# A change to a kernel

A Trainium2 kernel in raw Bass for eight cores. Each change is traced through the code before it is run; then its result is given, and at the end why.

## The inputs

From the reference program:

~~~python
kernel_name = 'mk_vit_tower_d1_tok_img768_r4_8f8e4e'
~~~

The reference program's inputs, by name, type and shape, before any split over the cores:

~~~text
x: float32 [64, 3, 224, 224]
L0_tok_W: float32 [192, 768]
L0_tok_b: float32 [192]
L0_attn_qkv_w: float32 [576, 192]
L0_attn_proj_w: float32 [192, 192]
L0_attn_proj_b: float32 [192]
L0_attn_rpe_w: float32 [16, 8]
L0_ffn_w_fc_sh: float32 [192, 192]
L0_ffn_w_proj_sh: float32 [192, 192]
L0_ffn_w1: float32 [8, 192, 192]
L0_ffn_w2: float32 [8, 192, 192]
L0_ffn_router_w: float32 [8, 192]
L0_ffn_balance_bias: float32 [8]
~~~

## The kernel

This version passes the check below. Parts that the changes do not touch are left out, as marked.

~~~python
import numpy as np
import concourse.bass as bass
from concourse import mybir
from concourse.alu_op_type import AluOpType as ALU
from contextlib import ExitStack
CORES = 8
IMAGES, CHANNELS, SIDE = 64, 3, 224
GRID = 14
PATCH = SIDE // GRID
TOKENS = GRID * GRID
C = 192
HEADS = 12
HD = C // HEADS
EXPERTS = 8
EPS = 1e-5
PAIRS = IMAGES // 2 // CORES
HALF = TOKENS // 2
TILES = 4
PT = 2 * TOKENS
# ... lines 20 to 23 left out
SLOT = 32
GROUPS = HEADS // 4
NEAR = 3
VD = C + HEADS * NEAR
HID = (EXPERTS + 1) * C
HT = (HID + 127) // 128
# ... lines 30 to 33 left out
UNITS = 2 * HEADS // 2
OGROUPS = 2 * GROUPS
PROB_BUFS = 2
SPREAD_BUFS = 4
WARMERS = 3
COPIES = 128 // EXPERTS
EARLY_GATES = 2
ALL_UNITS = PAIRS * UNITS
HEADS_IN_ALL = 2 * ALL_UNITS
SCORES, PROBT = 4, 4
# ... lines 44 to 50 stand in the diff
GATED_AT = {9: (0, 1), 10: (2, 3), 11: (4, 5), 12: (6, 7), 13: (8,), 14: (9, 10), 15: (11,)}
VECTOR_TILES = ((), (), (), (3, 5, 7, 9, 10, 11))
PASS_TILES = ((0, 1, 2, 3, 4), (5, 6, 7, 8), (9, 10, 11, 12, 13))
CHUNKS_AT = {(11, 0): ((0, 0, 0),), (12, 0): ((0, 0, 1),), (13, 0): ((0, 1, 0),), (13, 1): ((0, 1, 1),),
             (14, 0): ((1, 0, 0), (1, 0, 1)), (14, 1): ((1, 1, 0),), (15, 0): ((1, 1, 1),),
             (16, 0): ((2, 0, 0), (2, 0, 1)), (16, 1): ((2, 1, 0),), (17, 0): ((2, 1, 1),)}
# ... lines 57 to 60 left out
SLOTS = PAIRS * UNITS + 18
# ... lines 62 to 67 left out
def buckets():
    alpha, beta, gamma = 1.9, 3.8, 15.2
    at = np.stack(np.meshgrid(np.arange(GRID), np.arange(GRID), indexing="ij"), -1).reshape(-1, 2).astype(np.float64)
    far = np.round(np.sqrt(((at[:, None] - at[None]) ** 2).sum(-1)))
    log = np.minimum(np.round(alpha + np.log(np.maximum(far, 1e-09) / alpha) / np.log(gamma / alpha) * (beta - alpha)), beta)
    b = np.where(far <= alpha, np.round(far).astype(np.int64), log.astype(np.int64))
    return b - b.min()
def window(half, bucket):
    b = buckets()[half * HALF:(half + 1) * HALF]
    cols = np.nonzero((b == bucket).any(0))[0]
    return int(cols.min()), int(cols.max()) + 1
def unit(U):
    return U // UNITS, U % UNITS // (HEADS // 2), U % (HEADS // 2)
def planned(table, S):
    return [(f, n) for f in reversed(range(PAIRS)) for n in table.get(S - UNITS * (f + 1), ())]
def qk_due(S):
    if S == 0:
        return [(0, GROUPS - 1)]
    return [((S - at) // UNITS + 1, g) for g, at in enumerate(QK_AT)
            if (S - at) % UNITS == 0 and 1 <= (S - at) // UNITS + 1 < PAIRS]
def tiles_due(S, part):
    return [(f, i) for f in reversed(range(PAIRS)) for i in TILES_AT.get((S - UNITS * (f + 1), part), ())]
# ... lines 90 to 95 left out
def chunks_due(S, part):
    return [(f, *chunk) for f in range(PAIRS - 1) for chunk in CHUNKS_AT.get((S - UNITS * (f + 1), part), ())]
def added_due(table, S):
    due = [(f, *table[S - UNITS * (f + 1)]) for f in range(PAIRS - 1) if S - UNITS * (f + 1) in table]
# ... lines 100 to 102 left out
def shared_by_parts(S, part):
    uses = [(("fc", f, i), True, True) for f, i in tiles_due(S, part)]
    uses += [(("y", f, group, b), not second, second) for f, group, b, second in chunks_due(S, part)]
    if (S, part) in PATCHES_AT:
        q, t = PATCHES_AT[S, part]
        uses.append((("tok", q, t // 2), t % 2 == 0, t % 2 == 1))
    return uses
def ring_uses(S, part):
    p, s = divmod(S, UNITS)
    f, q = p - 1, p + 1
    keys, last = [], []
    U = S - VALUE_LAG
# ... lines 115 to 127 stand in the diff
        if q < PAIRS and s == XT_AT:
            keys += [("xt", q, 0), ("xt", q, 1)]
        keys += [("qk", pair, g, i) for pair, g in qk_due(S) for i in range(2)]
        if q < PAIRS and s == V_AT[0]:
            keys.append(("v", q, 0))
    return [(key, True, True) for key in keys] + shared_by_parts(S, part) + [(key, True, True) for key in last]
def bank_plan():
    bank_of, before, last = {}, {}, {}
# ... lines 136 to 149 left out
    for S in range(SLOTS):
        for part in range(2):
            for key, opens, closes in ring_uses(S, part):
# ... lines 153 to 167 left out
def vit_kernel(nc, a, out):
# ... lines 169 to 174 left out
    with ctx:
        def sb(name, shape, dt=f32):
            return ctx.enter_context(nc.sbuf_tensor(name, shape, dt))
        def sem(name):
            return ctx.enter_context(nc.semaphore(name))
        w_tok = sb("w_tok", [128, KX, C])
        b_tok = sb("b_tok", [HALF, 1, C])
        w_qk = sb("w_qk", [128, 2, 2, 2 * GROUPS * 128], f32r)
        k_far = sb("k_far", [128, 1])
        w_vd = sb("w_vd", [128, 2, 2, VD], f32r)
        w_proj = sb("w_proj", [128, GROUPS, C])
        w_fc = sb("w_fc", [128, 2, 2, HT * 128], f32r)
        w_out = sb("w_out", [128, HT, C])
        b_rt = sb("b_rt", [HALF, TILES, EXPERTS])
# ... lines 189 to 195 stand in the diff
        h = sb("h", [HALF, PAIRS, TILES, C])
        stats = sb("stats", [HALF, 2, TILES, 6])
        moments = sb("moments", [HALF, 2, TILES, 2])
        var_eps = sb("var_eps", [HALF, 2, TILES])
        minus_mean = sb("minus_mean", [HALF, 2, TILES])
# ... lines 201 to 205 left out
        xt = sb("xt", [128, 3, PT], f32r)
        x2t = sb("x2t", [128, 3, PT], f32r)
        queries = sb("queries", [128, GROUPS, PT], f32r)
        k = sb("k", [128, 2, GROUPS, PT], f32r)
        diff = sb("diff", [HALF, TILES, HEADS * NEAR])
        v = sb("v", [HALF, TILES, HEADS, SLOT])
# ... lines 212 to 217 stand in the diff
        picked = sb("picked", [HALF, TILES, EXPERTS])
        top = sb("top", [HALF, TILES, 8])
        top_at = sb("top_at", [HALF, TILES, 8], u32)
        top_no = sb("top_no", [HALF, TILES, 8])
        kept = sb("kept", [HALF, 2, TILES, EXPERTS])
        weight_sum = sb("weight_sum", [HALF, 3, TILES])
        comb_t = sb("comb_t", [128, PT])
        late_gates = sb("late_gates", [128, RT - EARLY_GATES, PT])
        hid = sb("hid", [128, RT + SHARED, PT])
        high = sb("high", [128, PT], f32r)
# ... lines 228 to 230 left out
        early_gates = w_tok[:].rearrange("q k c -> q (k c)")[:, 0:EARLY_GATES * PT].rearrange("q (j t) -> q j t", j=EARLY_GATES)
# ... lines 232 to 238 left out
        def at(*use):
            return bank[BANK_OF[use]]
        w_tok_in, norm_w_in, qk_w_in, attn_w_in, masks_raw_in, fc_w_in, late_w_in = (
            sem("w_tok_in"), sem("norm_w_in"), sem("qk_w_in"), sem("attn_w_in"), sem("masks_raw_in"), sem("fc_w_in"), sem("late_w_in"))
        x_in = [sem(f"x_in_{t}") for t in range(TILES)]
        masks_ready, fc_high_ready, fc_low_ready = sem("masks_ready"), sem("fc_high_ready"), sem("fc_low_ready")
        warm_in, constants_set = sem("warm_in"), sem("constants_set")
        weights_split, qk_w_split, qk_w_ready, bias_w_ready, bias_w_in = (
            sem("weights_split"), sem("qk_w_split"), sem("qk_w_ready"), sem("bias_w_ready"), sem("bias_w_in"))
        tok_ready, first_h_ready, h_raw_in, h_ready = (
            sem("tok_ready"), sem("first_h_ready"), sem("h_raw_in"), sem("h_ready"))
        stats_ready, moments_ready, factors_in, rstd_ready, norm_ready, xn_written, xn_ready = (
            [sem(name + which) for which in ("_1", "_2")]
            for name in ("stats_ready", "moments_ready", "factors_in", "rstd_ready", "norm_ready", "xn_written", "xn_ready"))
        xt_ready, xt_high_in, xt_in = sem("xt_ready"), sem("xt_high_in"), sem("xt_in")
        qk_ready, qk_high_in, qk_in = sem("qk_ready"), sem("qk_high_in"), sem("qk_in")
        v_ready, diff_in, v_in = sem("v_ready"), sem("diff_in"), sem("v_in")
        scores_ready, biased, max_ready, probs_ready = (
# ... lines 257 to 263 stand in the diff
        routing = sem("routing")
        comb_ready, combt_ready, combt_in = sem("comb_ready"), sem("combt_ready"), sem("combt_in")
        gates_in = [sem(f"gates_in_{n}") for n in range(EXPERTS // 2)]
        gated_ready = sem("gated_ready")
        shared_ready, shared_relu, shared_hid = sem("shared_ready"), sem("shared_relu"), sem("shared_hid")
        fc_ready, r_ready, squared, hid_by_pool, hid_by_vector = (
            sem("fc_ready"), sem("r_ready"), sem("squared"), sem("hid_by_pool"), sem("hid_by_vector"))
        y_ready, y_in, y_stored = sem("y_ready"), sem("y_in"), sem("y_stored")
        fc_raw = hid[:].rearrange("q j t -> q (j t)")[:, 0:2 * HT * 128].rearrange("q (c n) -> q c n", c=2)
        qk_raw = probs_rows[:].rearrange("q a b c t -> q (a b c t)")[:, 0:4 * GROUPS * 128].rearrange("q (c n) -> q c n", c=2)
        masks_raw = [o[0:HALF].rearrange("q a g t -> q (a g t)")[:, 2 * VD:2 * VD + NEAR * TOKENS],
                     probs_t[:].rearrange("q u j t -> q (u j t)")[:, 0:NEAR * TOKENS]]
        w_qo = w_proj[:].rearrange("q g c -> q (g c)")[:, 0:2 * CD].rearrange("q (c n) -> q c n", c=2)
        rpe = hid[:].rearrange("q j t -> q (j t)")[:, 2 * HT * 128:2 * HT * 128 + 6 * HEADS * NEAR].rearrange("q (a c n) -> q a c n", a=3, c=2)
        rpe_m, rpe_f, rpe_d = rpe[:, 0], rpe[:, 1], rpe[:, 2]
        w_vd_in = o[:].rearrange("q a g t -> q (a g t)")[:, 0:2 * VD].rearrange("q (c n) -> q c n", c=2)
        def flat(ap):
            return ap.rearrange("q c n -> q (c n)")
        norm_loads = [(b_tok[:], a["b_tok"]), (ident[:], a["ident"]), (low_rows[:], a["low_rows"])]
# ... lines 283 to 289 stand in the diff
            kind, n = use[0], use[1:]
            if kind == "tok":
                engine.wait_ge(*((first_h_ready, n[1] + 1) if n[0] == 0 else (h_raw_in, 2 * (n[0] - 1) + n[1] + 1)))
            elif kind == "bw":
                engine.wait_ge(bias_w_in, n[0] + 1)
            elif kind == "xt":
                engine.wait_ge(xt_in, 2 * n[0] + n[1] + 1)
            elif kind == "qk":
                engine.wait_ge(qk_in, 2 * GROUPS * n[0] + 2 * n[1] + n[2] + 1)
            elif kind == "v":
                engine.wait_ge(v_in, 2 * n[0] + n[1] + 1)
            elif kind == "scores":
                engine.wait_ge(probs_ready, n[0] + 1)
            elif kind == "probst":
# ... lines 304 to 310 stand in the diff
            elif kind == "x2t":
                engine.wait_ge(x2t_in, 2 * n[0] + n[1] + 1)
            elif kind == "shared":
                engine.wait_ge(shared_relu, SHARED * n[0] + n[1] + 1)
            elif kind == "logits":
                engine.wait_ge(exp_ready, n[0] + 1)
            elif kind == "combt":
                engine.wait_ge(combt_in, n[0] + 1)
            elif kind == "y":
                engine.wait_ge(y_in, PASSES * n[0] + 2 * n[1] + n[2] + 1)
            elif by_vector(*n):
# ... lines 322 to 339 left out
        def _(sp):
# ... lines 341 to 357 left out
            load(late_loads, late_w_in)
            for q in range(2, PAIRS):
                load_x(q)
            def load_gates(f):
# ... lines 362 to 364 left out
                def rows_from(e, rows):
                    return comb_t[e:128:EXPERTS, :].unsqueeze(1).to_broadcast([COPIES, rows // COPIES, PT])
# ... lines 367 to 383 left out
        def _(pool):
            pool.memset(minus_half[:], -0.5).then_inc(constants_set, 1)
            pool.memset(one[:], 1.0).then_inc(constants_set, 1)
            pool.memset(zeros[:], 0.0).then_inc(constants_set, 1)
            pool.memset(v[:], 1.0).then_inc(constants_set, 1)
            pool.wait_ge(constants_set, 4)
            def norm_factors(which, n):
# ... lines 391 to 393 left out
                pool.tensor_tensor(neg_mean[:, which], minus_mean[:, which], rstd[:, which], ALU.mult).then_inc(norm_ready[which], 1)
            def token_bias(q, b):
# ... lines 396 to 398 left out
                pool.tensor_tensor(tiles, tiles, b_tok[:].to_broadcast([HALF, 2, C]), ALU.add).then_inc(h_ready, 1)
# ... lines 400 to 404 left out
            def shared_square(f, n):
                tile = hid[:, RT + n, :]
                pool.wait_ge(shared_relu, SHARED * f + n + 1)
                pool.tensor_tensor(tile, tile, tile, ALU.mult).then_inc(shared_hid, 1)
            def tile_squared(f, i):
# ... lines 410 to 413 left out
                pool.tensor_tensor(tile, tile, tile, ALU.mult).then_inc(squared, 1)
            def tile_gated(f, i):
# ... lines 416 to 420 left out
                pool.tensor_tensor(tile, tile, gates(i), ALU.mult).then_inc(hid_by_pool, 1)
            norm_factors(0, 0)
            pool.wait_ge(masks_raw_in, 16 * len(mask_loads))
            for half in range(2):
                pool.tensor_copy(masks[:, half].rearrange("q m t -> q (m t)"), masks_raw[half]).then_inc(masks_ready, 1)
            for S in range(SLOTS):
                p, s = divmod(S, UNITS)
                f, q = p - 1, p + 1
                if 0 <= f < PAIRS and s == X2T_AT:
# ... lines 430 to 440 left out
                if 0 <= f < PAIRS and s == HIDDEN_AT:
# ... lines 442 to 444 left out
        def _(act):
            def fc_high(j):
                cols = slice(j * 128, (j + 1) * 128)
                act.wait_ge(fc_w_in, 16)
                nc.scalar.copy(w_fc[:, 0, :, cols], fc_raw[:, :, cols]).then_inc(fc_high_ready, 1)
            def h_raw(q, b):
                act.wait_ge(tok_ready, TILES * q + 2 * b + 2)
                nc.scalar.copy(h[:, q, 2 * b:2 * b + 2, :],
                               at("tok", q, b)[0:HALF, 0:2 * C].rearrange("q (t c) -> q t c", t=2)).then_inc(h_raw_in, 1)
            def normalised(which, n, src):
# ... lines 455 to 459 left out
                elif n:
# ... lines 461 to 463 left out
                for t in range(TILES):
                    last = nc.scalar.activation(xn[:, t, 0:C], src[:, t, :], ACT.Identity, bias=neg_mean[:, which, t:t + 1],
# ... lines 466 to 468 left out
                nc.scalar.copy(xn[:, :, C:CD], xn[:, :, CLO:C]).then_inc(xn_ready[which], 1)
            def xt_out(q):
                if q > 1:
                    act.wait_ge(x2t_in, 2 * (q - 1))
                for c in range(2):
                    act.wait_ge(xt_ready, 2 * q + c + 1)
                    nc.scalar.copy(xt[:, 0, :] if c == 0 else high[:], at("xt", q, c)[:, 0:PT]).then_inc(xt_high_in, 1)
            def x2t_out(f):
                act.wait_ge(xt_in, 2 * min(f + 2, PAIRS))
                for c in range(2):
                    act.wait_ge(x2t_ready, 2 * f + c + 1)
                    nc.scalar.copy(x2t[:, 0, :] if c == 0 else high[:], at("x2t", f, c)[:, 0:PT]).then_inc(x2t_high_in, 1)
            def qk_high(q, g):
                act.wait_ge(qk_ready, 2 * GROUPS * q + 2 * g + 1)
                nc.scalar.copy(q_high[:, g, :], at("qk", q, g, 0)[:, 0:PT]).then_inc(qk_high_in, 1)
                act.wait_ge(qk_ready, 2 * GROUPS * q + 2 * g + 2)
                nc.scalar.activation(k[:, 0, g, :], at("qk", q, g, 1)[:, 0:PT], ACT.Identity,
                                     bias=k_far[:, 0:1]).then_inc(qk_high_in, 1)
            def v_out(q, b):
                act.wait_ge(v_ready, 2 * q + b + 1)
                before = UNITS * (q - 1) + UNITS // 2 * (b + 1)
                if q:
                    act.wait_ge(max_ready, 2 * before)
                    act.wait_ge(pv_done, before // 2)
                source = at("v", q, b)[0:HALF, 0:2 * VD].rearrange("q (t c) -> q t c", t=2)
                nc.scalar.copy(diff[:, 2 * b:2 * b + 2, :], source[:, :, C:VD]).then_inc(diff_in, 1)
# ... lines 495 to 500 stand in the diff
                    act.wait_ge(probst_ready, 2 * (U - PROB_BUFS + 1))
# ... lines 502 to 509 stand in the diff
                    act.wait_ge(pv_done, (U - SPREAD_BUFS) // 2 + 1)
                nc.scalar.copy(probs_t[:, U % SPREAD_BUFS, jt, :], bank[PROBT][0:HALF, 0:PT]).then_inc(probst_in, 1)
            def o_out(U):
                pair, img, hp = unit(U)
                act.wait_ge(pv_done, U // 2 + 1)
                if pair > 1:
                    act.wait_ge(proj_ready, 2 * (pair - 1))
                nc.scalar.copy(o[:, pair % 2, hp // 2, img * TOKENS:(img + 1) * TOKENS], at("out", U // 2)[:, 0:TOKENS]).then_inc(o_in, 1)
            def shared_out(f):
                hid_free(act, f, 0)
                for n in range(SHARED):
                    act.wait_ge(shared_ready, SHARED * f + n + 1)
                    if n == 0:
                        if f:
                            gates_used(act, f - 1)
                        nc.scalar.copy(logits_t, at("shared", f, n)[LAST_ROWS:LAST_ROWS + EXPERTS, 0:PT]).then_inc(logits_in, 1)
                    nc.scalar.activation(hid[:, RT + n, :], at("shared", f, n)[:, 0:PT],
                                         ACT.Relu).then_inc(shared_relu, 1)
            def tile_out(f, i):
# ... lines 529 to 532 left out
                nc.scalar.activation(hid[:, i, :], at("fc", f, i)[:, 0:PT], ACT.Relu).then_inc(r_ready, 1)
# ... lines 534 to 539 left out
            v_out(0, 0)
            for S in range(SLOTS):
                p, s = divmod(S, UNITS)
                f, q = p - 1, p + 1
                chain = 0 <= f < PAIRS
                if S < ALL_UNITS:
# ... lines 546 to 551 stand in the diff
                    act.wait_ge(logits_ready, f + 1)
                    nc.scalar.activation(sig[:, 0].rearrange("q t e -> q (t e)"),
                                         at("logits", f)[0:HALF, 0:TILES * EXPERTS], ACT.Exp, scale=-1.0).then_inc(exp_ready, 1)
                for tile in tiles_due(S, 0):
                    tile_out(*tile)
                if chain and s == X2T_AT:
# ... lines 558 to 568 left out
                if chain and s == X2T_AT:
                    x2t_out(f)
                if chain and s == HIDDEN_AT:
                    shared_out(f)
                if chain and s == COMB_AT:
# ... lines 574 to 577 left out
                    nc.scalar.copy(comb_t[:], at("combt", f)[:, 0:PT]).then_inc(combt_in, 1)
# ... lines 579 to 582 left out
                for pair, g in qk_due(S):
                    qk_high(pair, g)
# ... lines 585 to 591 left out
        def _(dve):
            def qk_weights(g):
                def of_group(ap):
                    return ap.rearrange("q c (i g n) -> q c i g n", i=2, g=GROUPS)[:, :, :, g, :]
                raw, high_part, low = of_group(qk_raw), of_group(w_qk[:, 0]), of_group(w_qk[:, 1])
                dve.wait_ge(qk_w_in, 16)
                nc.vector.tensor_scalar(raw[:, :, 0, :], raw[:, :, 0, :], HD ** -0.5, None, ALU.mult).then_inc(qk_w_split, 1)
# ... lines 599 to 602 left out
            def bias_weights():
# ... lines 604 to 606 left out
                nc.vector.tensor_scalar(rpe_d, rpe_d, HD ** -0.5, None, ALU.mult).then_inc(weights_split, 1)
            def value_weights():
                for c in range(2):
                    dve.wait_ge(bias_w_ready, c + 1)
                    nc.vector.tensor_copy(w_vd_in[:, c, C:VD], at("bw", c)[:, 0:HEADS * NEAR]).then_inc(bias_w_in, 1)
# ... lines 612 to 619 left out
            def moments_of(which, n):
# ... lines 621 to 627 left out
                nc.vector.tensor_scalar(minus_mean[:, which], moments[:, which, :, 0], -1.0, None,
                                        ALU.mult).then_inc(factors_in[which], 1)
            def low_part(out_ap, value, high):
                return nc.vector.tensor_tensor(out_ap, value, plain(high), ALU.subtract)
            def stack(out_ap, high, value, which, rows=128):
                return nc.vector.scalar_tensor_tensor(out=out_ap, in0=plain(high), scalar=low_rows[0:rows, which:which + 1],
                                                      in1=value, op0=ALU.mult, op1=ALU.add)
            def h_from(b):
                dve.wait_ge(tok_ready, 2 * b + 2)
                nc.vector.tensor_tensor(
                    h[:, 0, 2 * b:2 * b + 2, :], at("tok", 0, b)[0:HALF, 0:2 * C].rearrange("q (t c) -> q t c", t=2),
                    b_tok[:].to_broadcast([HALF, 2, C]), ALU.add).then_inc(first_h_ready, 1)
            def xt_stacks(q):
                dve.wait_ge(xt_high_in, 2 * q + 1)
                low_part(xt[:, 1, :], at("xt", q, 0)[:, 0:PT], xt[:, 0, :]).then_inc(xt_in, 1)
                dve.wait_ge(xt_high_in, 2 * q + 2)
                stack(xt[:, 2, :], high[:], at("xt", q, 1)[:, 0:PT], LOW_CHI).then_inc(xt_in, 1)
            def qk_low(q, g):
                n = 2 * GROUPS * q + 2 * g
                dve.wait_ge(qk_high_in, n + 1)
                stack(queries[:, g, :], q_high[:, g, :], at("qk", q, g, 0)[:, 0:PT], LOW_HD).then_inc(qk_in, 1)
                dve.wait_ge(qk_high_in, n + 2)
                dve.wait_ge(qk_in, n + 1)
                nc.vector.scalar_tensor_tensor(out=k[:, 1, g, :], in0=at("qk", q, g, 1)[:, 0:PT], scalar=k_far[:, 0:1],
                                               in1=plain(k[:, 0, g, :]), op0=ALU.add, op1=ALU.subtract).then_inc(qk_in, 1)
            def bias(U, e):
                pair, img, hp = unit(U)
                done = 2 * U + e
                scores = at("scores", done)
                dve.wait_ge(scores_ready, U + 1)
                if hp == 0 and e == 0:
                    dve.wait_ge(diff_in, 2 * pair + img + 1)
                for i, m in enumerate((2, 1, 0)):
                    for half in range(2):
                        lo, hi = window(half, m)
                        if i:
                            dve.wait_ge(biased, 6 * done + 2 * i + half - 1)
                        of = (2 * hp + e) * NEAR + m
                        sc = scores[0:HALF, half * TOKENS + lo:half * TOKENS + hi]
                        nc.vector.scalar_tensor_tensor(
                            out=sc, in0=masks[:, half, m, lo:hi],
                            scalar=diff[:, 2 * img + half, of:of + 1], in1=sc,
                            op0=ALU.mult, op1=ALU.add).then_inc(biased, 1)
            def row_max(U, e):
                dve.wait_ge(biased, 12 * U + 6 * e + 6)
                if U >= PROB_BUFS:
                    dve.wait_ge(probs_ready, 2 * (U - PROB_BUFS) + e + 1)
                nc.vector.tensor_reduce(neg_max[:, U % PROB_BUFS, e, :],
# ... lines 676 to 686 stand in the diff
                nc.vector.tensor_tensor(rows, at("proj", f, b)[0:HALF, 0:2 * C].rearrange("q (t c) -> q t c", t=2),
                                        rows, ALU.add).then_inc(h2_ready, 1)
                dve.wait_ge(h2_ready, 2 * f + b + 1)
                statistics(1, h[:, f], b)
            def x2t_stacks(f):
                dve.wait_ge(x2t_high_in, 2 * f + 1)
                low_part(x2t[:, 1, :], at("x2t", f, 0)[:, 0:PT], x2t[:, 0, :]).then_inc(x2t_in, 1)
                dve.wait_ge(x2t_high_in, 2 * f + 2)
                stack(x2t[:, 2, :], high[:], at("x2t", f, 1)[:, 0:PT], LOW_CHI).then_inc(x2t_in, 1)
            def route(f):
# ... lines 697 to 705 left out
                then(nc.vector.reciprocal(sig[:, 2], sig[:, 1]))
                then(nc.vector.tensor_tensor(picked[:], sig[:, 2], b_rt[:], ALU.add), ahead_of_max=True)
# ... lines 708 to 714 left out
                for best in range(2):
                    last = nc.vector.tensor_tensor(hot[:, best], expert_no[:],
                                                   top_no[:, :, best:best + 1].to_broadcast([HALF, TILES, EXPERTS]),
# ... lines 718 to 720 left out
                then(nc.vector.tensor_tensor(kept[:, 1], kept[:, 0], sig[:, 2], ALU.mult))
                then(nc.vector.tensor_reduce(weight_sum[:, 0], kept[:, 1], AX.X, ALU.add))
                then(nc.vector.tensor_scalar(weight_sum[:, 1], weight_sum[:, 0], 1e-20, None, ALU.add))
                nc.vector.reciprocal(weight_sum[:, 2], weight_sum[:, 1]).then_inc(comb_ready, 1)
                dve.wait_ge(comb_ready, 2 * f + 1)
                dve.wait_ge(xt_ready, 2 * min(f + 3, PAIRS))
                nc.vector.tensor_tensor(comb[:], kept[:, 1].unsqueeze(2).to_broadcast([HALF, TILES, COPIES, EXPERTS]),
                                        weight_sum[:, 2].unsqueeze(2).unsqueeze(3).to_broadcast([HALF, TILES, COPIES, EXPERTS]),
                                        ALU.mult).then_inc(comb_ready, 1)
            def gated_square(f, i):
                value, tile = at("fc", f, i)[:, 0:PT], hid[:, i, :]
# ... lines 732 to 734 left out
                nc.vector.scalar_tensor_tensor(out=tile, in0=value, scalar=0.0, in1=gates(i),
                                               op0=ALU.max, op1=ALU.mult).then_inc(gated_ready, 1)
                dve.wait_ge(gated_ready, RT * f + i + 1 - relus(f, i + 1))
                nc.vector.tensor_tensor(tile, value, tile, ALU.mult).then_inc(hid_by_vector, 1)
            def pass_added(f, group, b):
                rows = h[:, f, 2 * b:2 * b + 2, :]
# ... lines 741 to 746 left out
                nc.vector.tensor_tensor(y[:, 2 * b:2 * b + 2, :] if last else rows,
                                        at("y", f, group, b)[0:HALF, 0:2 * C].rearrange("q (t c) -> q t c", t=2),
                                        rows, ALU.add).then_inc(y_in, 1)
            def last_y_out():
                f = PAIRS - 1
                dve.wait_ge(y_stored, 2 * 16 * f)
                for b in range(2):
                    dve.wait_ge(y_ready, PASSES * f + b + 1)
                    nc.vector.tensor_tensor(y[:, 2 * b:2 * b + 2, :],
                                            at("last y", b)[0:HALF, 0:2 * C].rearrange("q (t c) -> q t c", t=2),
# ... lines 757 to 773 left out
            dve.wait_ge(masks_ready, 2)
            for S in range(SLOTS):
                p, s = divmod(S, UNITS)
                f, q = p - 1, p + 1
                chain = 0 <= f < PAIRS
# ... lines 779 to 789 stand in the diff
                    h2_from(f, 1)
                    moments_of(1, f)
                if chain and s == X2T_AT + 1:
                    x2t_stacks(f)
                if q < PAIRS and s == XT_AT + 2:
                    xt_stacks(q)
                if chain and s == LOGITS_AT + 1:
                    route(f)
                if added_due(ADDED_FIRST_AT, S):
                    pass_added(*added_due(ADDED_FIRST_AT, S))
# ... lines 800 to 806 stand in the diff
                    statistics(0, h[:, q], 0)
                    statistics(0, h[:, q], 1)
                    moments_of(0, q)
                if chain and s == PROJ_AT:
                    h2_from(f, 0)
# ... lines 812 to 818 left out
        def _(pe):
            def taken(*use):
                if BEFORE[use]:
                    emptied(pe, BEFORE[use])
                return at(*use)
            def bias_weights():
                pe.wait_ge(weights_split, 2)
                for c in range(2):
                    to = taken("bw", c)
                    for kt, kn in ((0, CLO), (1, CHI)):
                        last = nc.tensor.matmul(to[:, 0:HEADS * NEAR], w_qo[0:kn, kt, c * 128:(c + 1) * 128],
                                                rpe_d[0:kn, kt, :], start=kt == 0, stop=kt == 1)
                    last.then_inc(bias_w_ready, 1)
            def transposes(name, n, ready):
                for c in range(2):
                    to = taken(name, n, c)
                    for t in range(TILES):
                        last = nc.tensor.transpose(to[:, t * HALF:(t + 1) * HALF],
                                                   xn[:, t, c * 128:(c + 1) * 128], ident[0:HALF, 0:HALF])
                    last.then_inc(ready, 1)
            def channels(out_ap, w, xs, stationary_x):
                terms = ((w(0, 0), xs(0), 128), (w(0, 0), xs(1), 128), (w(1, 0), xs(0), 128),
                         (w(0, 1), xs(2), 128), (w(1, 1), xs(2), 128))
                for i, (wa, xa, rows) in enumerate(terms):
                    left, right = (xa, wa) if stationary_x else (wa, xa)
                    last = nc.tensor.matmul(out_ap, left[0:rows], right[0:rows], start=i == 0, stop=i == len(terms) - 1)
                return last
            def patch_products(q, t):
                pe.wait_ge(x_in[t], 16 * q + 16)
                to = taken("tok", q, t // 2) if t % 2 == 0 else at("tok", q, t // 2)
                for kt in range(KX):
                    last = nc.tensor.matmul(to[0:HALF, (t % 2) * C:(t % 2 + 1) * C],
# ... lines 851 to 855 left out
            def qk_products(q, g):
# ... lines 857 to 860 left out
                for i in range(2):
                    cols = slice((i * GROUPS + g) * 128, (i * GROUPS + g + 1) * 128)
                    channels(taken("qk", q, g, i)[:, 0:PT], lambda part, c: w_qk[:, part, c, cols],
                             lambda n: xt[:, n, :], False).then_inc(qk_ready, 1)
            def v_products(q, b):
                pe.wait_ge(xt_in, 2 * q + 2)
                to = taken("v", q, b)
                for t in (2 * b, 2 * b + 1):
                    last = channels(to[0:HALF, (t % 2) * VD:(t % 2 + 1) * VD], lambda part, c: w_vd[:, part, c],
                                    lambda n: xt[:, n, t * HALF:(t + 1) * HALF], True)
                last.then_inc(v_ready, 1)
            def scores(U):
                pair, img, hp = unit(U)
                to = [taken("scores", 2 * U + e) for e in range(2)]
                g, slot = divmod(2 * hp, 4)
                if img == 0:
                    pe.wait_ge(qk_in, 2 * GROUPS * pair + 2 * g + 2)
                both = [slice((slot + e) * SLOT, (slot + e + 1) * SLOT) for e in range(2)]
                keys = slice(img * TOKENS, (img + 1) * TOKENS)
                for half in range(2):
                    rows = slice(img * TOKENS + half * HALF, img * TOKENS + (half + 1) * HALF)
                    for part in range(2):
                        for e in range(2):
                            last = nc.tensor.matmul(to[e][0:HALF, half * TOKENS:(half + 1) * TOKENS], queries[both[e], g, rows],
                                                    k[both[e], part, g, keys], start=part == 0, stop=part == 1)
                last.then_inc(scores_ready, 1)
            def probs_transposed(U, jt):
                if jt == 0:
                    pe.wait_ge(probs_ready, 2 * U + 2)
                to = taken("probst", U, jt)
                for e in range(2):
                    for half in range(2):
                        first = e * TOKENS + half * HALF
                        last = nc.tensor.transpose(to[0:HALF, first:first + HALF],
                                                   probs[:, U % PROB_BUFS, e, half, jt * HALF:(jt + 1) * HALF],
                                                   ident[0:HALF, 0:HALF])
                last.then_inc(probst_ready, 1)
            def values(U):
                pair, img, hp = unit(U)
                pe.wait_ge(probst_in, 2 * U + 2)
                if hp == 1:
                    pe.wait_ge(v_in, 2 * pair + img + 1)
                to = taken("out", U // 2)
                for jt in range(2):
                    for n in range(4):
                        last = nc.tensor.matmul(
                            to[n * SLOT:(n + 1) * SLOT, 0:TOKENS], v[:, 2 * img + jt, 2 * hp - 2 + n, :],
# ... lines 908 to 920 stand in the diff
                        last = nc.tensor.matmul(to[0:HALF, (t % 2) * C:(t % 2 + 1) * C],
                                                o[:, f % 2, g, t * HALF:(t + 1) * HALF], w_proj[:, g, :],
                                                start=g == 0, stop=g == GROUPS - 1)
                last.then_inc(proj_ready, 1)
            def first_product(to, j):
                return channels(to[:, 0:PT], lambda part, c: w_fc[:, part, c, j * 128:(j + 1) * 128], lambda n: x2t[:, n, :], False)
            def shared_products(f):
# ... lines 928 to 930 left out
                for n, j in enumerate(SHARED_ORDER):
                    first_product(taken("shared", f, n), j).then_inc(shared_ready, 1)
            def logits_transposed(f):
                pe.wait_ge(logits_in, f + 1)
                to = taken("logits", f)
                for t in range(TILES):
                    last = nc.tensor.matmul(to[0:HALF, t * EXPERTS:(t + 1) * EXPERTS],
                                            logits_t[:, t * HALF:(t + 1) * HALF],
                                            ident[LAST_ROWS:LAST_ROWS + EXPERTS, LAST_ROWS:LAST_ROWS + EXPERTS],
                                            start=True, stop=True)
                last.then_inc(logits_ready, 1)
            def gates_transposed(f):
                pe.wait_ge(comb_ready, 2 * f + 2)
                to = taken("combt", f)
                for t in range(TILES):
                    last = nc.tensor.transpose(to[:, t * HALF:(t + 1) * HALF],
                                               comb[:, t].rearrange("q a e -> q (a e)"), ident[0:HALF, 0:HALF])
                last.then_inc(combt_ready, 1)
            def tile_products(f, i):
                first_product(taken("fc", f, i), i).then_inc(fc_ready, 1)
            def second_operands(f, n):
# ... lines 952 to 957 left out
                return hid[:, RT + n if shared else j, :], w_out[:, j, :]
            def second_chunk(f, group, b, second):
                to = at("y", f, group, b) if second else taken("y", f, group, b)
                t = 2 * b + second
                for i, n in enumerate(PASS_TILES[group]):
                    tile, weights = second_operands(f, n)
                    last = nc.tensor.matmul(to[0:HALF, second * C:(second + 1) * C], tile[:, t * HALF:(t + 1) * HALF], weights,
# ... lines 965 to 967 left out
            def last_second_products(tiles):
                operands = [(n, *second_operands(PAIRS - 1, n)) for n in tiles]
                for b in range(2):
                    to = taken("last y", b) if 0 in tiles else at("last y", b)
                    if 0 in tiles:
                        for part in range(4):
                            nc.tensor.matmul(to[0:HALF, part * C // 2:(part + 1) * C // 2], zeros[:, 0:HALF], zeros[:, 0:C // 2],
                                             start=part == 0, stop=False)
                    for n, tile, weights in operands:
                        for t in (2 * b, 2 * b + 1):
                            last = nc.tensor.matmul(to[0:HALF, (t % 2) * C:(t % 2 + 1) * C], tile[:, t * HALF:(t + 1) * HALF],
                                                    weights, start=False, stop=n == HT - 1 and t % 2 == 1)
                    if HT - 1 in tiles:
                        last.then_inc(y_ready, 1)
            def short_products(S):
# ... lines 983 to 991 stand in the diff
                        pe.wait_ge(xn_ready[1], f + 1)
                        transposes("x2t", f, x2t_ready)
                    if s == HIDDEN_AT:
                        shared_products(f)
                    if s == COMB_AT:
# ... lines 997 to 1001 left out
                for pair, g in qk_due(S):
                    qk_products(pair, g)
# ... lines 1004 to 1006 left out
            for n in range(WARMERS):
                nc.tensor.matmul(bank[0][:, 0:PT], late_gates[:, 0, 0:128], late_gates[:, 0, :], start=True, stop=True)
# ... lines 1009 to 1020 left out
            for S in range(SLOTS):
# ... lines 1022 to 1025 left out
                if 0 <= S // UNITS - 1 < PAIRS and S % UNITS == PROJ_AT:
                    projection(S // UNITS - 1, 0)
                if 0 <= S // UNITS - 1 < PAIRS and S % UNITS == LOGITS_AT:
                    logits_transposed(S // UNITS - 1)
                for tile in tiles_due(S, 0):
                    tile_products(*tile)
                for chunk in chunks_due(S, 0):
# ... lines 1033 to 1040 stand in the diff
                    values(S - VALUE_LAG)
                short_products(S)
                for tile in tiles_due(S, 1):
                    tile_products(*tile)
                for chunk in chunks_due(S, 1):
                    second_chunk(*chunk)
# ... lines 1047 to 1050 left out
def lay_out(i):
    f = np.float32
    def two(w):
        return np.ascontiguousarray(np.stack([w[:CLO], np.concatenate([w[CLO:], w[CLO:]])], 1))
    r = {}
    x = i["x"].reshape(CORES * PAIRS, 2, CHANNELS, GRID, PATCH, GRID, PATCH).transpose(0, 2, 4, 6, 1, 3, 5)
    r["x"] = np.ascontiguousarray(x.reshape(CORES, PAIRS, KX, 128, TILES, HALF).transpose(0, 1, 3, 4, 2, 5))
    r["w_tok"] = np.ascontiguousarray(i["L0_tok_W"].T.reshape(KX, 128, C).transpose(1, 0, 2))
    r["b_tok"] = np.ascontiguousarray(np.broadcast_to(i["L0_tok_b"], (HALF, 1, C)))
    w = i["L0_attn_qkv_w"]
    qk = w[:2 * C].T.reshape(C, 2 * GROUPS, 4, HD)
    r["w_qk"] = two(np.concatenate([qk, qk], -1).reshape(C, -1)).reshape(128, -1)
    r["w_qo"] = two(np.concatenate([w[:C], w[:C, CLO:]], 1))
    r["w_v"] = two(np.ascontiguousarray(w[2 * C:].T))
    rpe = i["L0_attn_rpe_w"]
    near, far = np.zeros((HEADS, HD, HEADS, NEAR), f), np.zeros((HEADS, HD, HEADS, NEAR), f)
    k_far = np.ascontiguousarray(np.broadcast_to(rpe[:, NEAR], (4, 2, HD)))
    for n in range(HEADS):
        near[n, :, n, :] = rpe[:, :NEAR]
        far[n, :, n, :] = rpe[:, NEAR:NEAR + 1]
    r["rpe_m"], r["rpe_f"] = two(near.reshape(C, -1)), two(far.reshape(C, -1))
    r["k_far"] = k_far.reshape(128, 1)
    proj = np.zeros((GROUPS, 4, SLOT, C), f)
# ... lines 1074 to 1083 stand in the diff
    fc[:, HID:HID + EXPERTS] = i["L0_ffn_router_w"].T
    r["w_fc"] = two(fc).reshape(128, -1)
    wo = np.zeros((HT * 128, C), f)
    wo[:EXPERTS * C] = i["L0_ffn_w2"].reshape(EXPERTS * C, C)
    wo[EXPERTS * C:HID] = i["L0_ffn_w_proj_sh"]
    r["w_out"] = np.ascontiguousarray(wo.reshape(HT, 128, C).transpose(1, 0, 2))
    r["b_rt"] = np.ascontiguousarray(np.broadcast_to(i["L0_ffn_balance_bias"], (HALF, TILES, EXPERTS)))
    b = buckets().reshape(2, HALF, TOKENS)
    r["masks"] = np.ascontiguousarray(np.stack([b == m for m in range(NEAR)], 2).transpose(1, 0, 2, 3).reshape(HALF, 2, -1).astype(f))
    r["ident"] = np.eye(128, dtype=f)
    row = np.arange(128)
    low = [row >= CHI, row % SLOT >= HD]
    r["low_rows"] = np.where(np.stack(low, 1), -1.0, 0.0).astype(f)
    r["expert_no"] = np.ascontiguousarray(np.broadcast_to(np.arange(EXPERTS, dtype=f), (HALF, TILES, EXPERTS)))
    return r
def kernel(**inputs):
    import concourse.bacc as bacc
    from concourse.bass_utils import run_bass_kernel_spmd
    arrays = lay_out({k: np.asarray(v) for k, v in inputs.items()})
# ... lines 1103 to 1105 left out
    args = {k[3:]: nc.dram_tensor(k, v.shape, mybir.dt.from_np(v.dtype), kind="ExternalInput").ap()
            for k, v in per_core[0].items()}
    out = nc.dram_tensor("out", (PAIRS, TILES, HALF, C), mybir.dt.float32, kind="ExternalOutput").ap()
    vit_kernel(nc, args, out)
    got = run_bass_kernel_spmd(nc, per_core, core_ids=list(range(CORES)))
    return np.concatenate([got.results[c]["out"].reshape(IMAGES // CORES, TOKENS, C) for c in range(CORES)])
~~~

## The check

Each version is built for the chip and then run in the instruction-level simulator with its race detector on. The run must end, and the outputs must be finite and agree with the reference within bounds. A version can fail by a data race, a semaphore race, a deadlock, NaN or inf, wrong values, a read of memory that it has not written, or a refusal by the build. The simulator fills memory that was never written with NaN and refuses most reads of bytes that still belong to an earlier tile.

## Change 1, to the kernel above

~~~diff
--- before.py
+++ after.py
@@ -44,7 +44,7 @@
 RING, WIDE_RING, WIDE_FROM = (5, 6, 7), (5, 6, 7, 2, 3, 4), ALL_UNITS + 4
 Y_LAST = (0, 1)
 VALUE_LAG = 2
-SUMS_AT, SUMS_LAST_AT, PROJ_AT, X2T_AT, HIDDEN_AT, LOGITS_AT, COMB_AT = 0, 2, 3, 4, 5, 6, 7
+INV_AT, INV_LAST_AT, PROJ_AT, X2T_AT, HIDDEN_AT, LOGITS_AT, COMB_AT = 0, 2, 3, 4, 5, 6, 7
 TILES_AT = {(6, 0): (0,), (6, 1): (1,), (7, 0): (2, 3), (7, 1): (4,), (8, 0): (5,), (9, 0): (6, 7), (10, 0): (8,), (11, 0): (9,),
             (12, 0): (10,), (12, 1): (11,)}
 SQUARED_AT = {7: (0, 1), 8: (2, 3, 4), 9: (5,), 10: (6, 7), 11: (8,), 12: (9,), 13: (10, 11)}
@@ -115,13 +115,13 @@
     if part and 0 <= U < ALL_UNITS and U % 2:
         keys.append(("out", U // 2))
     if 0 <= f < PAIRS:
-        chain = {(SUMS_AT, 1): [("sums", f, 0), ("sums", f, 1)],
+        chain = {(INV_AT, 1): [("inv", f, 0), ("inv", f, 1)],
                  (PROJ_AT, 0): [("proj", f, 0)], (PROJ_AT, 1): [("proj", f, 1)],
                  (X2T_AT, 1): [("x2t", f, 0), ("x2t", f, 1)], (HIDDEN_AT, 1): [("shared", f, n) for n in range(SHARED)],
                  (LOGITS_AT, 0): [("logits", f)], (COMB_AT, 1): [("combt", f)]}
         keys += chain.get((s, part), [])
-        if (s, part) == (SUMS_LAST_AT, 0):
-            last.append(("sums", f, 2))
+        if (s, part) == (INV_LAST_AT, 0):
+            last.append(("inv", f, 2))
     if part:
         if p < PAIRS and s == V_AT[1]:
             keys.append(("v", p, 1))
@@ -189,7 +189,6 @@
         masks = sb("masks", [HALF, 2, NEAR, TOKENS], mybir.dt.uint8)
         ident = sb("ident", [128, 128])
         low_rows = sb("low_rows", [128, 2])
-        sum_rows = sb("sum_rows", [128, 128])
         expert_no = sb("expert_no", [HALF, TILES, EXPERTS])
         one = sb("one", [HALF, 1])
         x = sb("x", [128, TILES, KX, HALF])
@@ -212,6 +211,9 @@
         zeros = sb("zeros", [1, 128])
         probs_rows = sb("probs", [128, PROB_BUFS, 2, 2, TOKENS])
         neg_max = sb("neg_max", [HALF, PROB_BUFS, 2, 2])
+        prob_sum = sb("prob_sum", [HALF, 2, TILES, HEADS])
+        inv_sum = sb("inv_sum", [HALF, TILES, HEADS])
+        inv_wide = sb("inv_wide", [HALF, TILES, HEADS, SLOT])
         probs_t = sb("probs_t", [HALF, SPREAD_BUFS, 2, 2 * TOKENS])
         o = sb("o", [128, 2, GROUPS, PT])
         routes = sb("routes", [HALF, 5, TILES, EXPERTS])
@@ -257,7 +259,7 @@
             sem("scores_ready"), sem("biased"), sem("max_ready"), sem("probs_ready"))
         probst_ready, probst_in = sem("probst_ready"), sem("probst_in")
         pv_done, o_in = sem("pv_done"), sem("o_in")
-        sums_ready, inverse_in, o_normed = sem("sums_ready"), sem("inverse_in"), sem("o_normed")
+        inv_ready, inv_wide_in, inv_spread, o_normed = sem("inv_ready"), sem("inv_wide_in"), sem("inv_spread"), sem("o_normed")
         proj_ready, h2_ready = sem("proj_ready"), sem("h2_ready")
         x2t_ready, x2t_high_in, x2t_in, logits_in, logits_ready, exp_ready = (
             sem("x2t_ready"), sem("x2t_high_in"), sem("x2t_in"), sem("logits_in"), sem("logits_ready"), sem("exp_ready"))
@@ -283,7 +285,7 @@
         attn_loads = [(rpe_m, a["rpe_m"]), (rpe_f, a["rpe_f"]), (w_qo, a["w_qo"]), (k_far[:], a["k_far"]),
                       (w_vd_in[:, :, 0:C], a["w_v"])]
         mask_loads = [(masks_raw[half], a["masks"][:, half]) for half in range(2)]
-        late_loads = [(sum_rows[:], a["sum_rows"]), (expert_no[:], a["expert_no"]), (w_proj[:], a["w_proj"]), (b_rt[:], a["b_rt"]), (w_out[:], a["w_out"])]
+        late_loads = [(expert_no[:], a["expert_no"]), (w_proj[:], a["w_proj"]), (b_rt[:], a["b_rt"]), (w_out[:], a["w_out"])]
         def plain(ap):
             return ap.bitcast(f32)
         def emptied(engine, use):
@@ -304,7 +306,7 @@
                 engine.wait_ge(probst_in, 2 * n[0] + n[1] + 1)
             elif kind == "out":
                 engine.wait_ge(o_in, n[0] + 1)
-            elif kind == "sums":
+            elif kind == "inv":
                 engine.wait_ge(o_normed, GROUPS * n[0] + n[1] + 1)
             elif kind == "proj":
                 engine.wait_ge(h2_ready, 2 * n[0] + n[1] + 1)
@@ -495,6 +497,7 @@
                 nc.scalar.copy(v[:, 2 * b:2 * b + 2, :, 0:HD],
                                source[:, :, 0:C].rearrange("q t (n d) -> q t n d", d=HD)).then_inc(v_in, 1)
             def exponentials(U, e):
+                pair, img, hp = unit(U)
                 scores = at("scores", 2 * U + e)
                 act.wait_ge(max_ready, 2 * U + e + 1)
                 if e == 0 and U >= PROB_BUFS:
@@ -502,8 +505,14 @@
                 for half in range(2):
                     last = nc.scalar.activation(
                         probs[:, U % PROB_BUFS, e, half, :], scores[0:HALF, half * TOKENS:(half + 1) * TOKENS], ACT.Exp,
-                        bias=neg_max[:, U % PROB_BUFS, e, half:half + 1])
+                        bias=neg_max[:, U % PROB_BUFS, e, half:half + 1],
+                        accum_out=prob_sum[:, pair % 2, 2 * img + half, 2 * hp + e:2 * hp + e + 1])
                 last.then_inc(probs_ready, 1)
+            def inv_widened(f):
+                act.wait_ge(inv_ready, f + 1)
+                if f:
+                    act.wait_ge(inv_spread, GROUPS * f)
+                nc.scalar.copy(inv_wide[:], inv_sum[:].unsqueeze(3).to_broadcast([HALF, TILES, HEADS, SLOT])).then_inc(inv_wide_in, 1)
             def probst_out(U, jt):
                 act.wait_ge(probst_ready, 2 * U + jt + 1)
                 if jt == 0 and U >= SPREAD_BUFS:
@@ -546,6 +555,8 @@
                     exponentials(S, 0)
                 if 0 <= S - 1 < ALL_UNITS:
                     probst_out(S - 1, 0)
+                if chain and s == INV_AT:
+                    inv_widened(f)
                 if S == 0:
                     qk_high(0, 1)
                 if chain and s == LOGITS_AT:
@@ -676,11 +687,10 @@
                                         at("scores", 2 * U + e)[0:HALF, 0:PT].rearrange("q (i t) -> q i t", i=2), AX.X, ALU.max,
                                         negate=True).then_inc(max_ready, 1)
             def o_norm(f, g):
-                dve.wait_ge(sums_ready, GROUPS * f + g + 1)
-                sums, rows = at("sums", f, g)[:, 0:PT], o[:, f % 2, g, :]
-                nc.vector.reciprocal(sums, sums).then_inc(inverse_in, 1)
-                dve.wait_ge(inverse_in, GROUPS * f + g + 1)
-                nc.vector.tensor_tensor(rows, rows, sums, ALU.mult).then_inc(o_normed, 1)
+                dve.wait_ge(inv_spread, GROUPS * f + g + 1)
+                rows = o[:, f % 2, g, :]
+                dve.wait_ge(o_in, OGROUPS * f + GROUPS + g + 1)
+                nc.vector.tensor_tensor(rows, rows, at("inv", f, g)[:, 0:PT], ALU.mult).then_inc(o_normed, 1)
             def h2_from(f, b):
                 dve.wait_ge(proj_ready, 2 * f + b + 1)
                 rows = h[:, f, 2 * b:2 * b + 2, :]
@@ -779,11 +789,14 @@
                 if S < ALL_UNITS:
                     bias(S, 0)
                     row_max(S, 0)
+                if chain and s == INV_AT:
+                    dve.wait_ge(probs_ready, 2 * UNITS * (f + 1))
+                    nc.vector.reciprocal(inv_sum[:], prob_sum[:, f % 2]).then_inc(inv_ready, 1)
                 if S == 0:
                     qk_low(0, 1)
                 for pair, g in qk_due(S - 1):
                     qk_low(pair, g)
-                if chain and s == SUMS_AT + 1:
+                if chain and s == INV_AT + 1:
                     o_norm(f, 0)
                     o_norm(f, 1)
                 if chain and s == PROJ_AT + 1:
@@ -800,7 +813,7 @@
                 if S < ALL_UNITS:
                     bias(S, 1)
                     row_max(S, 1)
-                if chain and s == SUMS_LAST_AT:
+                if chain and s == INV_LAST_AT:
                     o_norm(f, 2)
                 if q < PAIRS and s == LN1_AT:
                     dve.wait_ge(h_ready, 2 * q)
@@ -908,13 +921,17 @@
                             probs_t[:, (U - 1 + n // 2) % SPREAD_BUFS, jt, n % 2 * TOKENS:(n % 2 + 1) * TOKENS],
                             start=jt == 0, stop=jt == 1)
                 last.then_inc(pv_done, 1)
-            def sums_spread(f, g):
-                pe.wait_ge(o_in, OGROUPS * f + GROUPS + g + 1)
-                if g == 0:
-                    pe.wait_ge(late_w_in, 16 * len(late_loads))
-                nc.tensor.matmul(taken("sums", f, g)[:, 0:PT], sum_rows[:], o[:, f % 2, g, :], start=True, stop=True).then_inc(sums_ready, 1)
+            def inverse_spread(f, g):
+                pe.wait_ge(inv_wide_in, f + 1)
+                to = taken("inv", f, g)
+                for t in range(TILES):
+                    last = nc.tensor.transpose(to[:, t * HALF:(t + 1) * HALF],
+                                               inv_wide[:, t, 4 * g:4 * g + 4, :].rearrange("q e d -> q (e d)"), ident[0:HALF, 0:HALF])
+                last.then_inc(inv_spread, 1)
             def projection(f, b):
                 pe.wait_ge(o_normed, GROUPS * (f + 1))
+                if f == 0 and b == 0:
+                    pe.wait_ge(late_w_in, 16 * len(late_loads))
                 to = taken("proj", f, b)
                 for t in (2 * b, 2 * b + 1):
                     for g in range(GROUPS):
@@ -983,9 +1000,9 @@
                 p, s = divmod(S, UNITS)
                 f, q = p - 1, p + 1
                 if 0 <= f < PAIRS:
-                    if s == SUMS_AT:
-                        sums_spread(f, 0)
-                        sums_spread(f, 1)
+                    if s == INV_AT:
+                        inverse_spread(f, 0)
+                        inverse_spread(f, 1)
                     if s == PROJ_AT:
                         projection(f, 1)
                     if s == X2T_AT:
@@ -1033,8 +1050,8 @@
                     second_chunk(*chunk)
                 if (S, 0) in PATCHES_AT:
                     patch_products(*PATCHES_AT[S, 0])
-                if 0 <= S // UNITS - 1 < PAIRS and S % UNITS == SUMS_LAST_AT:
-                    sums_spread(S // UNITS - 1, 2)
+                if 0 <= S // UNITS - 1 < PAIRS and S % UNITS == INV_LAST_AT:
+                    inverse_spread(S // UNITS - 1, 2)
                 if 0 <= S - 1 < ALL_UNITS:
                     probs_transposed(S - 1, 1)
                 if 0 <= S - VALUE_LAG < ALL_UNITS and (S - VALUE_LAG) % 2:
@@ -1074,10 +1091,6 @@
     proj[:, :, :HD] = i["L0_attn_proj_w"].T.reshape(GROUPS, 4, HD, C)
     proj[0, 0, HD] = i["L0_attn_proj_b"]
     r["w_proj"] = np.ascontiguousarray(proj.reshape(GROUPS, 128, C).transpose(1, 0, 2))
-    sums = np.zeros((4, SLOT, 4, SLOT), f)
-    for n in range(4):
-        sums[n, HD, n, :] = 1.0
-    r["sum_rows"] = sums.reshape(128, 128)
     fc = np.zeros((C, HT * 128), f)
     fc[:, :EXPERTS * C] = i["L0_ffn_w1"].transpose(1, 0, 2).reshape(C, EXPERTS * C)
     fc[:, EXPERTS * C:HID] = i["L0_ffn_w_fc_sh"]
~~~

### Trace

1. Hunks in order.
   - Constants: `SUMS_AT, SUMS_LAST_AT` become `INV_AT, INV_LAST_AT`, still 0 and 2.
   - `ring_uses`: keys `("sums", f, g)` become `("inv", f, g)` in the same positions.
   - SBUF: `sum_rows` goes; `prob_sum` [98,2,4,12], `inv_sum` [98,4,12] and `inv_wide` [98,4,12,32] arrive.
   - Semaphores: `sums_ready`, `inverse_in` go; `inv_ready`, `inv_wide_in`, `inv_spread` arrive; `o_normed` stays.
   - `late_loads` falls from five entries to four.
   - `emptied`: kind "inv" waits on `o_normed`.
   - ScalarE: `accum_out` on the exponentials; new `inv_widened`, called at s = 0.
   - VectorE: a reciprocal at s = 0; `o_norm` multiplies by the "inv" bank and waits on `inv_spread` and `o_in`.
   - TensorE: `inverse_spread` transposes; the `late_w_in` wait moves to `projection(0, 0)`.
   - Host: `r["sum_rows"]` goes.

2. Sizes. UNITS = 2*12//2 = 12, PAIRS = 4, ALL_UNITS = 48, GROUPS = 3, OGROUPS = 6, PT = 392, HALF = 98.

3. Does the sum reach the right column? In `scores`, `rows` for (img, half) start at img*196 + half*98, which is token tile t = 2*img+half, with the query on the partition. The exponential covers 196 keys of one query row, and `accum_out` goes to `[pair % 2, 2*img+half, 2*hp+e]`, shape [98,1]. Head: g, slot = divmod(2*hp, 4), head = 4g+slot+e = 2*hp+e. For U = 11: img 1, hp 5, heads 10 and 11, tiles 2 and 3. All 48 columns of a pair are written by its 24 (U, e) calls with two halves each. No column is accumulated by two instructions; the instruction's accumulator output is taken as one row sum.

4. Does the spread match `o`? `inv_wide[:, t, 4g:4g+4, :]` gives 128 columns, column 32n+d holding head 4g+n. Transposed, it fills partitions 32n+d and columns t*98..t*98+97. `values(U)` writes head 2*hp-2+n at partitions 32n: for hp = 3 heads 4..7, group hp//2 = 1. The token columns also agree, since img*196 + half*98 = t*98. Every row of a slot gets the inverse, so row HD, which holds the sum through the ones in `v`, becomes about 1 and still carries `proj[0, 0, HD]`, the projection bias. The remaining rows multiply zero weights.

5. Operands. The transposes are f32 in and f32 out, [98,128] against `ident[0:98, 0:98]`, the same form as `gates_transposed`. The last column is 391, and 1568 bytes fit a 2 KiB bank. Each transpose clears only written-bits and nothing accumulates in this bank, so clearing by the next one is harmless. The ScalarE copy has three free dims with a zero step last, within four dims. `o_norm` takes one PSUM input and one SBUF input, within the one-PSUM-input limit in the Trainium skill's "PSUM — Partial Sum Buffer".

6. Can VectorE read `prob_sum` early? It waits `probs_ready` >= 24*(f+1): 24, 48, 72, 96. Each `exponentials` call adds one, so 24 comes with U = 11, e = 1. All increments come from ScalarE, whose queue is strict FIFO. The increment sits on the second half; the first half precedes it. A cleared column cannot be left: the count includes every call of the pair.

7. Reuse of `prob_sum[:, f % 2]`. Pair 2 writes the half used by pair 0 from U = 24. ScalarE waited `inv_ready` >= 1 in `inv_widened(0)` at S = 12, long before. Closed.

8. Reuse of `inv_sum`. The reciprocal for f = 1 at S = 24 waits `probs_ready` >= 48, raised by ScalarE after `inv_widened(0)` in its FIFO. Reuse of `inv_wide`: the copy for f waits `inv_spread` >= 3f, all three transposed groups of f-1. For f = 1 that is 3, complete at S = 14 on TensorE.

9. Does s = 0 close a cycle? At S = 12, VectorE issues `bias(12, 0)` and `row_max(12, 0)` first, then waits 24. `exponentials(11, 1)` needs `max_ready` 24, raised by VectorE in slot 11. ScalarE then runs `exponentials(12, 0)` (needs `max_ready` 25, already issued), `probst_out(11, 0)`, then `inv_widened(0)`, which needs the reciprocal. TensorE waits for the copy only in `short_products(12)`, after `probs_transposed(11, 1)`, whose bank is emptied by `probst_out(11, 0)` ahead of the widening. At S = 48 no exponential remains; 96 was reached with U = 47. Some slot lines are left out, but the printed dependencies all point backwards.

10. `o_norm` ordering. It formerly inherited `o_in` through TensorE; now it waits `o_in` >= 6f+3+g+1 itself. For f = 0, g = 2 that is 6: U//2 = 5, from values at slot 13 and `o_out(11)`. The wait comes in part 1 of slot 14; formerly TensorE waited for the same value in part 0 of that slot, so the new place is no tighter. For g = 0 and 1 the values, 4 and 5, come from U = 7 and 9, with products at slots 9 and 11.

11. Bank hand-over. `inv_spread` rises on the last of four transposes to 3f+g+1; VectorE reads after it and raises `o_normed`, and the bank's next user waits for that value. VectorE no longer writes the bank, so the removed `inverse_in` guards nothing. `projection` waits `o_normed` >= 3(f+1).

12. Removed `late_w_in` wait: who needs those loads? `w_proj` is first read in `projection(0, 0)`, which now waits 16*4 = 64, matching four loads. `b_rt` and `expert_no` are read in `route`, after `exp_ready`, after `logits_ready` at s = 6 on TensorE, behind the projection at s = 3. `w_out` is read later on the same engine. No printed line reads `sum_rows` any more.

13. Space. New bytes: 384 + 192 + 6144 = 6720, less 512, so +6208 per partition. Weights, masks and constants up to `one` give about 65,000; `x` 9408, `h` 12288 and statistics 320 make 87,012. `xt`, `x2t`, `queries` 14112, `k` 9408, `diff` 576, `v` 6144, `zeros` 512 and `probs` 6272 with `neg_max` 32 make 124,068. The new 6720, `probs_t` 12544, `o` 9408, routing 1456, `comb_t` 1568, `late_gates` 15680, `hid` 21952 and `high` 1568 make 194,964. The declarations of `xn`, `q_high`, `comb`, `y` and small factors are left out; by their use they need at most about 4096 + 4704 + 2048 + 3072 + 100, giving at most near 208,984 against about 208 KiB. At least about 4 KB remain, but this cannot be closed from printed lines.

14. Weighing. Counts, layout, reuse and liveness close. The riskiest new access is VectorE's read of `prob_sum`, closed by `dve.wait_ge(probs_ready, 2 * UNITS * (f + 1))`. The residual risk is SBUF space. The forecast is a pass.

Verdict before the run: it passes the check (chance of passing: 85 in 100).

### Result

The version passed the check. It also gave the right result on a Trainium2 chip.

## Why change 1 passed

A near version failed with a semaphore race:

~~~text
SemaphoreRace: The program ends on core 0 but no engine of the core is ordered after these semaphore increments. Wait for each on core 0 before the program ends (a plain Pool drain also waits for Pool's own DMAs):
  semaphore $106 late_w_in: SP (I-78) (incremented it to 16), SP (I-79) (incremented it to 32), SP (I-80) (incremented it to 48), SP (I-81) (incremented it to 64)
~~~

From that version to this one:

~~~diff
--- before.py
+++ after.py
@@ -931,4 +931,6 @@
             def projection(f, b):
                 pe.wait_ge(o_normed, GROUPS * (f + 1))
+                if f == 0 and b == 0:
+                    pe.wait_ge(late_w_in, 16 * len(late_loads))
                 to = taken("proj", f, b)
                 for t in (2 * b, 2 * b + 1):
~~~

The easiest thing to lose was a wait that stood inside a deleted block. `sums_spread` held `pe.wait_ge(late_w_in, 16 * len(late_loads))` because it read `sum_rows`, and that same wait also covered `w_proj`, `b_rt`, `expert_no` and `w_out`. The change deletes the block. It puts the wait in `projection(0, 0)`, with the shortened list giving 16*4 = 64, directly ahead of the first matmuls that read `w_proj`.

The near version differs only by lacking those two lines. Its message names `late_w_in` at 16, 32, 48 and 64 from four SP instructions, with no engine ordered after them. The message therefore shows that no other wait covers these increments. The rule that each load's increment must be ordered before the program ends comes from the message. That a DMA has landed only at its full semaphore count comes from the Trainium skill's "DMA: Bandwidth & Descriptors". No run reported a race on the reads of `w_proj`.

The new chain holds separately. `dve.wait_ge(probs_ready, 2 * UNITS * (f + 1))` follows all 24 exponential calls of the pair, `inv_ready`, `inv_wide_in` and `inv_spread` carry the values on, and `o_norm` now waits for `o_in` itself.

The trace in hindsight. The forecast was right. Step 12 decided it: it asked who needed the removed wait and found it in `projection(0, 0)` at 64. It considered only readers, not the increments left unordered at the end of the program.

Step 13 is false in "make 87,012": 65,000 + 9408 + 12288 + 320 is 87,016, so "124,068" should be 124,072, "194,964" should be 194,968 and "208,984" should be 208,988.

Step 13 also estimated buffers whose declarations are left out; the pass settles that everything fits. Step 9 rested on left-out slot lines, and step 12 on left-out lines of `route`; the pass settles that this version neither deadlocks nor races in the simulator, and the chip run gave the right result.

To carry over. When a change deletes a block that held a load semaphore's wait, list every buffer that the wait covered, and check that the moved wait precedes their first reads, matches the new number of loads, and leaves no load increment unordered at the end of the program.
